# A change to a kernel

A Trainium2 kernel in Tile for eight cores. Each change is traced through the code before it is run; then its result is given, and at the end why.

## The inputs

From the reference program:

~~~python
kernel_name = 'mk_adaln_ffn_d1_seqx_r2_428bd9'
~~~

The reference program's inputs, by name, type and shape, before any split over the cores:

~~~text
x: bfloat16 [32, 128, 2048]
cond_128: bfloat16 [32, 128]
L0_cond_W0: bfloat16 [128, 128]
L0_cond_b0: bfloat16 [128]
L0_cond_W1: bfloat16 [128, 128]
L0_cond_b1: bfloat16 [128]
L0_cond_W2: bfloat16 [128, 8]
L0_cond_b2: bfloat16 [8]
L0_cond_weight: bfloat16 [8, 128, 128, 1]
L0_cond_bias_k: bfloat16 [8, 128]
L0_ffn_W_base: bfloat16 [2048, 2048]
L0_ffn_b_base: bfloat16 [2048]
L0_ffn_W_router: bfloat16 [8, 2048]
L0_ffn_b_router: bfloat16 [8]
L0_ffn_lora_A: bfloat16 [8, 2048, 16]
L0_ffn_lora_B: bfloat16 [8, 16, 2048]
~~~

## The kernel

This version passes the check below.

~~~python
import concourse.bass as bass
import concourse.tile as tile
from concourse import mybir
from concourse.libnrt import PhysicalAddress, logical_to_physical_core_id, get_dma_mask_from_physical
BF = mybir.dt.bfloat16
F32 = mybir.dt.float32
ALU = mybir.AluOpType
ACT = mybir.ActivationFunctionType
AX = mybir.AxisListType
ET = mybir.EngineType
RANKS = [list(range(8))]
S8 = ("core_a", "core_b", "hbm")
def input_shard_spec():
    return {
        "x": (S8, None, None),
        "cond_128": (S8, None),
        "L0_ffn_W_base": (None, S8),
        "L0_ffn_W_router": (None, S8),
        "L0_ffn_lora_A": (None, S8, None),
    }
def kernel(tc, ins, outs):
    nc = tc.nc
    out = outs[0]
    x = ins["x"]
    W = ins["L0_ffn_W_base"]
    NB, P, D = 4, 128, 2048
    NK = 16
    NL = 136
    DEP = mybir.DependencyInfo(mybir.DependencyClass.Sync, mybir.DependencyReason.DATA)
    from contextlib import ExitStack
    es = ExitStack()
    cst = es.enter_context(tc.sbuf_pool(name="cst", bufs=1))
    big = es.enter_context(tc.sbuf_pool(name="big", bufs=1))
    wrk = es.enter_context(tc.sbuf_pool(name="wrk", bufs=2))
    wrk1 = es.enter_context(tc.sbuf_pool(name="wrk1", bufs=1))
    pacc = es.enter_context(tc.psum_pool(name="pacc", bufs=4))
    py = es.enter_context(tc.psum_pool(name="py", bufs=2))
    pl = es.enter_context(tc.psum_pool(name="pl", bufs=1))
    ms = ExitStack()
    ms.enter_context(tc.manual_schedule())
    ident = cst.tile([P, P], BF, name="ident")
    nc.gpsimd.memset(ident[:], 0.0)
    nc.gpsimd.affine_select(out=ident[:], in_=ident[:], compare_op=ALU.not_equal, fill=1.0, base=0, pattern=[[-1, P]], channel_multiplier=1)
    condT = cst.tile([P, NB], BF, name="condT")
    w0 = cst.tile([P, P], BF, name="w0")
    b0 = cst.tile([P, 1], BF, name="b0")
    w1 = cst.tile([P, P], BF, name="w1")
    b1 = cst.tile([P, 1], BF, name="b1")
    w2 = cst.tile([P, 8], BF, name="w2")
    b2 = cst.tile([P, 8], BF, name="b2")
    bks = cst.tile([P, P], BF, name="bks")
    br = cst.tile([P, 8], BF, name="br")
    wk = cst.tile([P, 8, P], BF, name="wk")
    wr = cst.tile([8, 256], BF, name="wr")
    lb = cst.tile([P, D], BF, name="lb")
    bb = cst.tile([P, D], BF, name="bb")
    wn_all = big.tile([P, 16, 256], BF, name="wn_all")
    wn = [wn_all[:, a0:a0 + n, :] for a0, n in ((0, 2), (2, 2), (4, 4), (8, 4), (12, 4))]
    xb = [big.tile([P, D], BF, name=f"x{b}") for b in range(NB)]
    WID = (256, 256 + NL, 512, 512, 512)
    OFF = (0, 256, 512, 1024, 1536)
    send_all = big.tile([P, 2 * sum(WID)], BF, name="send_all")
    send = [send_all[:, 2 * sum(WID[:i]):2 * sum(WID[:i + 1])].rearrange("p (k c) -> p k c", k=2) for i in range(5)]
    WT = [big.tile([P, NK, w], BF, name=f"WT{i}") for i, w in enumerate(WID)]
    def load_wn(i):
        n = 128 * (2, 2, 4, 4, 4)[i]
        return nc.sync.dma_start(out=wn[i], in_=W[OFF[i]:OFF[i] + n, :].rearrange("(a p) d -> p a d", p=P))
    nc.gpsimd.dma_start(out=b1[:], in_=ins["L0_cond_b1"][:].rearrange("(p o) -> p o", o=1))
    nc.gpsimd.dma_start(out=w2[:], in_=ins["L0_cond_W2"][:, :])
    nc.gpsimd.dma_start(out=b2[:], in_=ins["L0_cond_b2"][:].rearrange("(o k) -> o k", o=1).to_broadcast([P, 8]))
    nc.sync.dma_start(out=condT[:], in_=ins["cond_128"][:, :].rearrange("b e -> e b"), allow_slow_non_contiguous=True)
    nc.scalar.dma_start(out=w0[:], in_=ins["L0_cond_W0"][:, :])
    nc.sync.dma_start(out=b0[:], in_=ins["L0_cond_b0"][:].rearrange("(p o) -> p o", o=1))
    nc.scalar.dma_start(out=w1[:], in_=ins["L0_cond_W1"][:, :])
    load_wn(0)
    nc.sync.dma_start(out=wk[:], in_=ins["L0_cond_weight"][:, :, :, :].rearrange("k o i u -> (k o i u)").rearrange("(p l i) -> p l i", p=P, l=8))
    nc.sync.dma_start(out=xb[0][:], in_=x[0, :, :])
    load_wn(1)
    bbr = cst.tile([P, D], BF, name="bbr")
    nc.sync.dma_start(out=bbr[0:1, :], in_=ins["L0_ffn_b_base"][:].rearrange("(o k) -> o k", o=1))
    cc_stack = ExitStack()
    NSLOT = 6
    st = big.tile([P, NSLOT, 7, 512], BF, name="st")
    cc = cc_stack.enter_context(tc.collective(replica_groups=RANKS, shared_outs=[t[:] for t in WT] + [st[:]], sems=5 + 20 + 16 + 2 + 5))
    nc.gpsimd.dma_start(
        out=bks[:],
        in_=ins["L0_cond_bias_k"][:, :].unsqueeze(1).to_broadcast([8, 16, P]),
    )
    nc.gpsimd.dma_start(out=wr[:], in_=ins["L0_ffn_W_router"][:, :])
    nc.gpsimd.dma_start(out=br[:], in_=ins["L0_ffn_b_router"][:].rearrange("(o k) -> o k", o=1).to_broadcast([P, 8]))
    body(tc, nc, ins, out, locals())
    ms.close()
    es.close()
def body(tc, nc, ins, out, env):
    from types import SimpleNamespace
    e = SimpleNamespace(**env)
    NB, P, D, NK, NL = e.NB, e.P, e.D, e.NK, e.NL
    cst, big, wrk, pacc, py, pl = e.cst, e.big, e.wrk, e.pacc, e.py, e.pl
    ident, wn, send, WT, xb, WID, OFF = e.ident, e.wn, e.send, e.WT, e.xb, e.WID, e.OFF
    zc = cst.tile([P, 1], F32, name="zc")
    nc.vector.memset(zc[:], 0.0)
    gd = cst.tile([P, 1], F32, name="gd")
    nc.scalar.activation(gd[:], zc[:], ACT.Gelu)
    one0 = cst.tile([P, P], BF, name="one0")
    nc.vector.memset(one0[:], 0.0)
    nc.vector.memset(one0[0:1, :], 1.0)
    ones8 = cst.tile([P, 8], F32, name="ones8")
    nc.vector.memset(ones8[:], 1.0)
    invk = cst.tile([P, 8], F32, name="invk")
    for k in range(8):
        nc.vector.memset(invk[:, k:k + 1], 1.0 / (k + 1))
    m16 = cst.tile([P, 16], F32, name="m16")
    nc.vector.tensor_reduce(out=m16[:], in_=ident[:].rearrange("p (k s) -> p s k", k=8), axis=AX.X, op=ALU.add)
    sel = cst.tile([P, 8], F32, name="sel")
    nc.vector.tensor_reduce(out=sel[:], in_=ident[:].rearrange("p (k s) -> p k s", k=8), axis=AX.X, op=ALU.add)
    def transpose_piece(i, evac):
        n = (2, 2, 4, 4, 4)[i]
        last = None
        pt = pacc.tile([P, 2, 512], BF, tag="acc", name="pt")
        for kk in range(2):
            for a in range(n):
                nc.tensor.transpose(pt[:, kk, a * P:(a + 1) * P], wn[i][:, a, kk * P:(kk + 1) * P], ident[:])
        dst = send[i][:, :, 0:n * P]
        if evac == "dve":
            last = nc.vector.tensor_copy(out=dst, in_=pt[:, :, 0:n * P])
        else:
            last = nc.scalar.copy(dst, pt[:, :, 0:n * P])
        return last
    cc_state = {}
    def held(dma, on):
        tc.add_manual_dep(dma.ins, on.ins.name, e.DEP, reason="keep the queue free for the gather")
    b0f = cst.tile([P, 1], F32, name="b0f")
    nc.vector.tensor_copy(out=b0f[:], in_=e.b0[:])
    b1f = cst.tile([P, 1], F32, name="b1f")
    nc.vector.tensor_copy(out=b1f[:], in_=e.b1[:])
    pwm = py.tile([P, P], F32, tag="py", name="pwm")
    def warm(n):
        for _ in range(n):
            nc.tensor.matmul(pwm[:], lhsT=one0[:], rhs=one0[:], start=True, stop=True)
    p1 = pl.tile([P, NB], F32, tag="lr", name="p1")
    nc.tensor.matmul(p1[:], lhsT=e.w0[:], rhs=e.condT[:], start=True, stop=True)
    h1 = cst.tile([P, NB], BF, name="h1")
    nc.scalar.activation(h1[:], p1[:], ACT.Gelu, bias=b0f[:])
    ev0 = transpose_piece(0, "dve")
    held(nc.sync.dma_start(out=xb[1][:], in_=e.x[1, :, :]), ev0)
    for kk in range(2):
        nc.sync.dma_start(
            out=send[1][:, kk, 256:384].rearrange("p (e r) -> p e r", e=8),
            in_=ins["L0_ffn_lora_A"][:, kk * P:(kk + 1) * P, :].rearrange("e p r -> p e r"),
        )
    nc.sync.dma_start(out=xb[2][:], in_=e.x[2, :, :])
    p2 = pl.tile([P, NB], F32, tag="rt", name="p2")
    nc.tensor.matmul(p2[:], lhsT=e.w1[:], rhs=h1[:], start=True, stop=True)
    h2 = cst.tile([P, NB], BF, name="h2")
    nc.scalar.activation(h2[:], p2[:], ACT.Gelu, bias=b1f[:])
    p3 = pl.tile([P, NB, 8], F32, tag="lr", name="p3")
    for b in range(NB):
        nc.tensor.matmul(p3[:, b, :], lhsT=h2[:, b:b + 1].to_broadcast([P, P]), rhs=e.w2[:], start=True, stop=True)
    warm(18)
    z = cst.tile([P, NB, 8], F32, name="z")
    nc.vector.tensor_tensor(out=z[:], in0=p3[:], in1=e.b2[:].unsqueeze(1).to_broadcast([P, NB, 8]), op=ALU.add)
    mx = cst.tile([P, NB], F32, name="mx")
    nc.vector.tensor_reduce(out=mx[:], in_=z[:], axis=AX.X, op=ALU.max)
    nc.vector.tensor_tensor(out=z[:], in0=z[:], in1=mx[:].unsqueeze(2).to_broadcast([P, NB, 8]), op=ALU.subtract)
    ex = cst.tile([P, NB, 8], F32, name="ex")
    nc.scalar.activation(ex[:], z[:], ACT.Exp)
    exs = cst.tile([P, NB, 8], F32, name="exs")
    nc.vector.tensor_tensor(out=exs[:], in0=ex[:], in1=sel[:].unsqueeze(1).to_broadcast([P, NB, 8]), op=ALU.mult)
    exo = cst.tile([P, NB], F32, name="exo")
    nc.vector.tensor_reduce(out=exo[:], in_=exs[:], axis=AX.X, op=ALU.add)
    am = cst.tile([P, NB, 16], BF, name="am")
    nc.vector.tensor_tensor(
        out=am[:], in0=exo[:].unsqueeze(2).to_broadcast([P, NB, 16]),
        in1=m16[:].unsqueeze(1).to_broadcast([P, NB, 16]), op=ALU.mult,
    )
    ssum = cst.tile([P, NB], F32, name="ssum")
    nc.vector.tensor_reduce(out=ssum[:], in_=ex[:], axis=AX.X, op=ALU.add)
    rs = cst.tile([P, NB], F32, name="rs")
    nc.vector.reciprocal(rs[:], ssum[:])
    pagg = pacc.tile([P, 8, NB, 16], F32, tag="acc", name="pagg")
    for l in range(8):
        nc.tensor.matmul(pagg[:, l, :, :].rearrange("p b s -> p (b s)"), lhsT=e.wk[:, l, :], rhs=am[:].rearrange("p b s -> p (b s)"), start=True, stop=True)
    pab = pacc.tile([P, NB, P], F32, tag="acc", name="pab")
    for b in range(NB):
        nc.tensor.matmul(pab[:, b, :], lhsT=am[:, b, 0:1].to_broadcast([P, P]), rhs=e.bks[:], start=True, stop=True)
    agg = [cst.tile([P, P], BF, name=f"agg{b}") for b in range(NB)]
    aggb = [cst.tile([P, P], BF, name=f"aggb{b}") for b in range(NB)]
    for b in range(NB):
        nc.vector.tensor_scalar(
            out=agg[b][:].rearrange("p (s l) -> p s l", l=8), in0=pagg[:, :, b, :].rearrange("p l s -> p s l"),
            scalar1=rs[:, b:b + 1], scalar2=None, op0=ALU.mult,
        )
        nc.scalar.activation(aggb[b][:], pab[:, b, :], ACT.Copy, scale=rs[:, b:b + 1])
    yT = [big.tile([P, NK, P], BF, name=f"yT{b}") for b in range(NB)]
    def y_group(b, g, act=False, pool=None):
        pk = (pool or py).tile([P, 4, P], F32, tag=("acc" if pool else "py"), name="pk")
        for q in range(4):
            k = 4 * g + q
            if act:
                nc.tensor.matmul(pk[:, q, :], lhsT=one0[:], rhs=aggb[b][:], start=True, stop=False)
            nc.tensor.matmul(pk[:, q, :], lhsT=xb[b][:, k * P:(k + 1) * P], rhs=agg[b][:], start=not act, stop=True)
        dst = yT[b][:, 4 * g:4 * g + 4, :]
        if act:
            nc.scalar.copy(dst, pk[:])
        else:
            nc.vector.tensor_tensor(out=dst, in0=pk[:], in1=aggb[b][:].unsqueeze(1).to_broadcast([P, 4, P]), op=ALU.add)
    def ys(b, at):
        return {k: (lambda g=g: y_group(b, g)) for k, g in at.items()}
    def add_residual(b, c0, c1, acc):
        return nc.vector.tensor_tensor(out=xb[b][:, c0:c1], in0=acc, in1=xb[b][:, c0:c1], op=ALU.add)
    def add_bias(b):
        nc.gpsimd.tensor_tensor(out=xb[b][:], in0=xb[b][:], in1=e.bb[:], op=ALU.add)
    def main_first(b, at={}):
        acc = pacc.tile([P, 512], F32, tag="acc", name="acc")
        for k in range(NK):
            if k in at:
                at[k]()
            nc.tensor.matmul(acc[:, 0:256], lhsT=yT[b][:, k, :], rhs=WT[0][:, k, :], start=(k == 0), stop=(k == NK - 1))
        return acc
    cc = e.cc
    def gather(i):
        inc = cc.remote_dma_broadcast_einops(
            WT[i][:].rearrange("p (r k) c -> p r (k c)", r=8),
            send[i].rearrange("p k c -> p (k c)"),
            remote_sem=cc.sems[i], repeat="R p f -> S p R f", local_sem=cc.sems[43 + i],
        )
        cc.wait_inc(cc.sems[i], inc, acquire=[WT[i][:]])
    whT = cst.tile([P, NB, P], BF, name="whT")
    def sparsemax(b, plr):
        zz = wrk.tile([P, 8], F32, name="zz")
        nc.vector.tensor_tensor(out=zz[:], in0=plr[:, 128:136], in1=e.br[:], op=ALU.add)
        so = wrk.tile([P, 8], F32, name="so")
        nc.vector.max(so[:], zz[:])
        cs = wrk.tile([P, 8], F32, name="cs")
        nc.vector.tensor_tensor_scan(cs[:], ones8[:], so[:], -1.0, ALU.mult, ALU.add)
        nc.vector.tensor_tensor(out=cs[:], in0=cs[:], in1=invk[:], op=ALU.mult)
        tau = wrk.tile([P, 1], F32, name="tau")
        nc.vector.tensor_reduce(out=tau[:], in_=cs[:], axis=AX.X, op=ALU.max)
        nc.vector.tensor_scalar(out=zz[:], in0=zz[:], scalar1=tau[:], scalar2=0.0, op0=ALU.subtract, op1=ALU.max)
        wh = wrk.tile([P, 8, 16], BF, name="wh")
        nc.vector.tensor_tensor(
            out=wh[:], in0=plr[:, 0:128].rearrange("p (e r) -> p e r", e=8),
            in1=zz[:].unsqueeze(2).to_broadcast([P, 8, 16]), op=ALU.mult,
        )
        return wh
    def wht(b, wh):
        pw = py.tile([P, P], BF, tag="py", name="pw")
        nc.tensor.transpose(pw[:], wh[:].rearrange("p e r -> p (e r)"), ident[:])
        nc.scalar.copy(whT[:, b, :], pw[:])
    def finish_first(b, acc):
        nc.tensor.matmul(acc[:, 256:512], lhsT=whT[:, b, :], rhs=e.lb[:, 256:512], start=False, stop=True)
        nc.tensor.matmul(acc[:, 0:256], lhsT=whT[:, b, :], rhs=e.lb[:, 0:256], start=True, stop=True)
        add_residual(b, 0, 512, acc[:])
    def sent(i):
        cc.wait_inc(
            cc.sems[43 + i], nc.gpsimd.remote_dma_broadcast_local_sem_inc,
            acquire_for_writing=[send[i]], block_collective=True,
        )
    HK = NK // 2
    wt1f = WT[1][:].rearrange("p k c -> p (k c)")
    tA = [
        WT[0][:].rearrange("p k c -> p (k c)").rearrange("p (k c) -> p k c", k=HK),
        wt1f[:, 0:4096].rearrange("p (k c) -> p k c", k=HK),
        WT[3][:, 0:HK, :],
        e.wn_all[:].rearrange("p a c -> p (a c)").rearrange("p (k c) -> p k c", k=HK),
    ]
    tB = [
        wt1f[:, 4096:6144].rearrange("p (k c) -> p k c", k=HK),
        e.send_all[:, 0:2048].rearrange("p (k c) -> p k c", k=HK),
        WT[4][:, 0:HK, 256:512],
        e.bbr[:].rearrange("p (k c) -> p k c", k=HK),
    ]
    def sub(dst, a, b):
        nc.vector.tensor_tensor(out=dst, in0=a, in1=b, op=ALU.subtract)
    class Cols:
        def __init__(self, o0, w, n0, n1, t, name):
            self.o0, self.w, self.t = o0, w, t
            self.b11, self.b21 = n0[:, 0:HK, :], n0[:, HK:NK, :]
            self.b12, self.b22 = n1[:, 0:HK, :], n1[:, HK:NK, :]
            self.lbd = cst.tile([P, w], BF, name="lbd" + name)
        def combine(self, i):
            t = self.t
            if i == 0:
                sub(t[0], self.b12, self.b11)
            elif i == 1:
                sub(t[1], self.b22, t[0])
            elif i == 2:
                sub(t[2], self.b22, self.b12)
            else:
                sub(t[3], self.b21, t[1])
                sub(self.lbd[:], e.lb[:, self.o0:self.o0 + self.w], e.lb[:, self.o0 + self.w:self.o0 + 2 * self.w])
    class Rows:
        def __init__(self, ba, bc):
            self.ba, self.bc = ba, bc
            self.a11, self.a12 = yT[ba][:, 0:HK, :], yT[ba][:, HK:NK, :]
            self.a21, self.a22 = yT[bc][:, 0:HK, :], yT[bc][:, HK:NK, :]
            s1, s2, s4 = [big.tile([P, HK, P], BF, name=f"s{i}{ba}") for i in (1, 2, 4)]
            self.s = [s1[:], s2[:], self.a21, s4[:]]
        def combine(self, *which):
            s = self.s
            for i in which:
                if i == 0:
                    nc.vector.tensor_tensor(out=s[0], in0=self.a21, in1=self.a22, op=ALU.add)
                else:
                    sub(s[i], *((s[0], self.a11), (self.a11, self.a21), (self.a12, s[1]))[i - 1])
    class Super:
        def __init__(self, rows, cols):
            self.r, self.c, self.w = rows, cols, cols.w
            self.bank = {}
            self.hooks = {}
        def prod(self, i, lhs, rhs, lora=None):
            w = self.w
            acc = pacc.tile([P, 512], F32, tag="acc", name="acc")
            self.bank[i] = acc[:, 0:w]
            for k in range(HK):
                for f in self.hooks.pop((i, k), ()):
                    f()
                nc.tensor.matmul(acc[:, 0:w], lhsT=lhs[:, k, :], rhs=rhs[:, k, :], start=(k == 0), stop=(lora is None and k == HK - 1))
            if lora is not None:
                nc.tensor.matmul(acc[:, 0:w], lhsT=whT[:, lora[0], :], rhs=lora[1], start=False, stop=True)
        def tmp(self, name):
            t = (e.wrk1 if name in ("t12", "t22") else wrk).tile([P, 512], F32, name=name)
            return t[:, 0:self.w]
        def cut(self, row, col):
            o0 = self.c.o0 + col * self.w
            return ((self.r.ba, self.r.bc)[row], o0, o0 + self.w)
        def xs(self, row, col):
            b, o0, o1 = self.cut(row, col)
            return xb[b][:, o0:o1]
        def lb(self, col):
            o0 = self.c.o0 + col * self.w
            return e.lb[:, o0:o0 + self.w]
        def add(self, dst, a, b):
            nc.vector.tensor_tensor(out=dst, in0=a, in1=b, op=ALU.add)
        def p1(self):
            self.prod(1, self.r.a11, self.c.b11)
            self.u = self.tmp("u")
            nc.scalar.copy(self.u, self.bank[1])
            self.t11 = self.tmp("t11")
            self.add(self.t11, self.u, self.xs(0, 0))
        def p2(self):
            self.prod(2, self.r.a12, self.c.b21, (self.r.ba, self.lb(0)))
            self.add(self.xs(0, 0), self.bank[2], self.t11)
        def p6(self):
            self.prod(6, self.r.s[1], self.c.t[1])
            self.add(self.u, self.bank[6], self.u)
            self.t12 = self.tmp("t12")
            self.add(self.t12, self.u, self.xs(0, 1))
        def p5(self):
            self.prod(5, self.r.s[0], self.c.t[0])
            self.add(self.t12, self.bank[5], self.t12)
            self.t22 = self.tmp("t22")
            self.add(self.t22, self.bank[5], self.xs(1, 1))
        def p7(self):
            self.prod(7, self.r.s[2], self.c.t[2], (self.r.bc, self.lb(1)))
            self.add(self.u, self.bank[7], self.u)
            self.add(self.xs(1, 1), self.t22, self.u)
            self.add(self.u, self.u, self.xs(1, 0))
        def p4(self):
            self.prod(4, self.r.a22, self.c.t[3], (self.r.bc, self.c.lbd[:]))
            self.add(self.xs(1, 0), self.bank[4], self.u)
        def p3(self):
            self.prod(3, self.r.s[3], self.c.b22, (self.r.ba, self.lb(1)))
            self.add(self.xs(0, 1), self.bank[3], self.t12)
    accs = {}
    whs = {}
    def main_second(b, at={}):
        acc = pacc.tile([P, 512], F32, tag="acc", name="acc")
        plr = pl.tile([P, NL], F32, tag=("lr", "rt")[b % 2], name="plr")
        for k in range(NK):
            if k in at:
                at[k]()
            nc.tensor.matmul(acc[:, 256:512], lhsT=yT[b][:, k, :], rhs=WT[1][:, k, 0:256], start=(k == 0), stop=False)
            nc.tensor.matmul(plr[:], lhsT=yT[b][:, k, :], rhs=WT[1][:, k, 256:392], start=(k == 0), stop=(k == NK - 1))
        accs[b] = acc
        whs[b] = sparsemax(b, plr)
    def first(b, at={}):
        acc = main_first(b, at)
        return add_residual(b, 0, 256, acc[:, 0:256])
    def lora_steps(b, k0, k1):
        return {k0: lambda: wht(b, whs[b]), k1: lambda: finish_first(b, accs[b])}
    def plan_of(cuts):
        plan = []
        unit = at = 0
        for cut in cuts:
            w = cut[2] - cut[1]
            plan.append((*cut, unit, at, at + w))
            at += w
            if at == 512:
                unit, at = unit + 1, 0
        return plan
    def exchange(plan, i0, i1, local):
        st = e.st
        arrive, credit = cc.sems[5:25], cc.sems[25:41]
        units = plan[-1][3] + 1
        for arm in tc.SwitchCoreId([ET.Pool, ET.SP], n=128):
            rank = arm.logical % 8
            base = arm.logical - rank
            phys0 = logical_to_physical_core_id(base)
            p0 = PhysicalAddress.from_phys(phys0)
            peers = [logical_to_physical_core_id(base + r) for r in range(1, 8)]
            bits = [bin(get_dma_mask_from_physical(ph, phys0)).count("1") for ph in peers]
            sent = 0
            for i, (b, o0, o1, u, s0, s1) in enumerate(plan):
                if not i0 <= i < i1:
                    continue
                slot = u % e.NSLOT
                if rank == 0:
                    nc.sync.dma_start(out=out[b, :, o0:o1], in_=xb[b][:, o0:o1])
                    cc.wait_inc(arrive[i], sum(bits), acquire=[st[:, slot, :, s0:s1]])
                    nc.sync.dma_start(
                        out=out[:, :, o0:o1].rearrange("(r b) t o -> b t r o", b=NB)[b, :, 1:8, :],
                        in_=st[:, slot, :, s0:s1],
                    )
                    if s1 == 512 and u + e.NSLOT < units:
                        for r in range(1, 8):
                            pa = PhysicalAddress.from_phys(peers[r - 1])
                            mask = get_dma_mask_from_physical(phys0, peers[r - 1])
                            cc.remote_sem_update(
                                credit[u], pid=pa.pnc, routing_id=pa.rid, dma_engine_mask=mask & -mask,
                                release=[st[:, slot, r - 1, :]], local_sem=local,
                            )
                            sent += 1
                else:
                    if s0 == 0 and u >= e.NSLOT:
                        cc.wait_inc(credit[u - e.NSLOT], 1, block_collective=True)
                    cc.remote_dma(
                        st[:, slot, rank - 1, s0:s1], xb[b][:, o0:o1], remote_sem=arrive[i],
                        pid=p0.pnc, routing_id=p0.rid,
                        dma_engine_mask=get_dma_mask_from_physical(peers[rank - 1], phys0),
                        local_sem=local,
                    )
                    sent += bits[rank - 1]
            if sent and local is not None:
                cc.wait_inc(local, sent, block_collective=True)
    gather(0)
    ev1 = transpose_piece(1, "act")
    pwr = pl.tile([P, 2, 8], BF, tag="rt", name="pwr")
    for kk in range(2):
        nc.tensor.transpose(pwr[:, kk, :], e.wr[:, kk * P:(kk + 1) * P], ident[0:8, 0:8])
    nc.scalar.copy(send[1][:, :, 384:392], pwr[:])
    y_group(0, 0)
    y_group(0, 1, True)
    y_group(0, 2, False, pacc)
    y_group(0, 3, True, pacc)
    for q in range(4):
        pb = (pacc, py)[q % 2].tile([P, 512], F32, tag=("acc", "py")[q % 2], name="pb")
        nc.tensor.matmul(pb[:], lhsT=one0[0:1, :], rhs=e.bbr[0:1, q * 512:(q + 1) * 512], start=True, stop=True)
        nc.scalar.copy(e.bb[:, q * 512:(q + 1) * 512], pb[:])
    r0 = first(0, ys(1, {10: 0, 13: 1}))
    held(nc.sync.dma_start(out=xb[3][:], in_=e.x[3, :, :]), r0)
    for i in range(2, 5):
        e.load_wn(i)
    nc.sync.dma_start(out=e.lb[:], in_=ins["L0_ffn_lora_B"][:, :, :].rearrange("e r o -> (e r) o"))
    gather(1)
    add_bias(0)
    first(1, {**ys(1, {0: 2, 4: 3}), **ys(2, {10: 0, 13: 1})})
    add_bias(1)
    first(2, ys(2, {0: 2, 4: 3}))
    add_bias(2)
    r01, r23 = Rows(0, 1), Rows(2, 3)
    cA = Cols(512, 512, WT[2][:], WT[3][:], tA, "A")
    cB = Cols(1536, 256, WT[4][:, :, 0:256], WT[4][:, :, 256:512], tB, "B")
    main_second(0)
    r01.combine(0, 1, 3)
    y_group(3, 0)
    transpose_piece(2, "act")
    gather(2)
    y_group(3, 1)
    transpose_piece(3, "dve")
    gather(3)
    y_group(3, 2)
    transpose_piece(4, "act")
    add_bias(3)
    first(3, ys(3, {2: 3}))
    main_second(1, lora_steps(0, 2, 8))
    r23.combine(0, 1)
    main_second(2, lora_steps(1, 11, 15))
    A01, A23, B01, B23 = Super(r01, cA), Super(r23, cA), Super(r01, cB), Super(r23, cB)
    plan = plan_of(
        [(b, 0, 512) for b in range(NB)]
        + [A01.cut(0, 0), A23.cut(0, 0), A01.cut(1, 1), A01.cut(1, 0), A01.cut(0, 1)]
        + [A23.cut(1, 1), A23.cut(1, 0), A23.cut(0, 1)]
        + [t.cut(*rc) for t in (B01, B23) for rc in ((0, 0), (1, 1), (1, 0), (0, 1))]
    )
    for i in range(3):
        sent(i)
    exchange(plan, 0, 2, None)
    gather(4)
    cA.combine(0)
    main_second(3, lora_steps(2, 11, 15))
    r23.combine(3)
    steps3 = lora_steps(3, 5, 7)
    A01.hooks = {(1, k): [f] for k, f in steps3.items()}
    A01.p1()
    r01.combine(2)
    A23.p1()
    A01.p2()
    cA.combine(1)
    A23.p2()
    cA.combine(2)
    cA.combine(3)
    A01.p6()
    A01.p5()
    A01.p7()
    r23.combine(2)
    A01.p4()
    A01.p3()
    cB.combine(0)
    A23.p6()
    cB.combine(1)
    A23.p5()
    A23.p7()
    cB.combine(2)
    A23.p4()
    cB.combine(3)
    A23.p3()
    for t in (B01, B23):
        t.p1()
        t.p6()
        t.p2()
        t.p5()
        t.p7()
        t.p4()
        t.p3()
    exchange(plan, 2, len(plan), cc.sems[42])
    for i in (3, 4):
        sent(i)
    e.cc_stack.close()
~~~

## The check

Each version is built for the chip and then run in the instruction-level simulator with its race detector on. The run must end, and the outputs must be finite and agree with the reference within bounds. A version can fail by a data race, a semaphore race, a deadlock, NaN or inf, wrong values, a read of memory that it has not written, or a refusal by the build. The simulator fills memory that was never written with NaN and refuses most reads of bytes that still belong to an earlier tile. Tile gives a tile its slot at its first write; tiles of one tag take their slots in the order in which the code first writes them, while other ready work may be reordered; a deadlock over slots is found when the kernel is built. The race detector takes semaphore waits and drains, with what follows from them, as order. Queue order serves between TensorE's matmuls and transposes, except in the row-tile case below; on another engine it does not order a compute instruction's write after an earlier compute instruction's read, whatever the distance. It also counts as data races, when nothing orders them, two engines on one PSUM bank and 32-partition quadrant, reads included; two matmuls from different row tiles of one tiling mode into one bank and quadrant; and two Pool instructions in which different Q7 cores both read or both write the same 16 partitions, the cores being counted from each operand's start partition. A wait on an engine's compute instruction covers its earlier compute instructions. Most reads of SBUF or PSUM bytes last written under another tensor's name are refused, padding included.

## Change 1, to the kernel above

~~~diff
--- before.py
+++ after.py
@@ -81,7 +81,7 @@
     cc_stack = ExitStack()
     NSLOT = 6
     st = big.tile([P, NSLOT, 7, 512], BF, name="st")
-    cc = cc_stack.enter_context(tc.collective(replica_groups=RANKS, shared_outs=[t[:] for t in WT] + [st[:]], sems=5 + 20 + 16 + 2 + 5))
+    cc = cc_stack.enter_context(tc.collective(replica_groups=RANKS, shared_outs=[t[:] for t in WT] + [st[:]], sems=32))
     nc.gpsimd.dma_start(
         out=bks[:],
         in_=ins["L0_cond_bias_k"][:, :].unsqueeze(1).to_broadcast([8, 16, P]),
@@ -222,7 +222,7 @@
         inc = cc.remote_dma_broadcast_einops(
             WT[i][:].rearrange("p (r k) c -> p r (k c)", r=8),
             send[i].rearrange("p k c -> p (k c)"),
-            remote_sem=cc.sems[i], repeat="R p f -> S p R f", local_sem=cc.sems[43 + i],
+            remote_sem=cc.sems[i], repeat="R p f -> S p R f", local_sem=cc.sems[27 + i],
         )
         cc.wait_inc(cc.sems[i], inc, acquire=[WT[i][:]])
     whT = cst.tile([P, NB, P], BF, name="whT")
@@ -253,7 +253,7 @@
         add_residual(b, 0, 512, acc[:])
     def sent(i):
         cc.wait_inc(
-            cc.sems[43 + i], nc.gpsimd.remote_dma_broadcast_local_sem_inc,
+            cc.sems[27 + i], nc.gpsimd.remote_dma_broadcast_local_sem_inc,
             acquire_for_writing=[send[i]], block_collective=True,
         )
     HK = NK // 2
@@ -344,11 +344,11 @@
         def p6(self):
             self.prod(6, self.r.s[1], self.c.t[1])
             self.add(self.u, self.bank[6], self.u)
-            self.t12 = self.tmp("t12")
-            self.add(self.t12, self.u, self.xs(0, 1))
+            self.add(self.t12, self.t12, self.u)
         def p5(self):
             self.prod(5, self.r.s[0], self.c.t[0])
-            self.add(self.t12, self.bank[5], self.t12)
+            self.t12 = self.tmp("t12")
+            self.add(self.t12, self.bank[5], self.xs(0, 1))
             self.t22 = self.tmp("t22")
             self.add(self.t22, self.bank[5], self.xs(1, 1))
         def p7(self):
@@ -391,7 +391,7 @@
         return plan
     def exchange(plan, i0, i1, local):
         st = e.st
-        arrive, credit = cc.sems[5:25], cc.sems[25:41]
+        arrive, credit = cc.sems[5:25], cc.sems[25]
         units = plan[-1][3] + 1
         for arm in tc.SwitchCoreId([ET.Pool, ET.SP], n=128):
             rank = arm.logical % 8
@@ -400,7 +400,16 @@
             p0 = PhysicalAddress.from_phys(phys0)
             peers = [logical_to_physical_core_id(base + r) for r in range(1, 8)]
             bits = [bin(get_dma_mask_from_physical(ph, phys0)).count("1") for ph in peers]
-            sent = 0
+            sent = 0 if rank == 0 else i0 * bits[rank - 1]
+            def give(v):
+                for r in range(1, 8):
+                    pa = PhysicalAddress.from_phys(peers[r - 1])
+                    mask = get_dma_mask_from_physical(phys0, peers[r - 1])
+                    cc.remote_sem_update(
+                        credit, pid=pa.pnc, routing_id=pa.rid, dma_engine_mask=mask & -mask,
+                        release=[st[:, v % e.NSLOT, r - 1, :]], local_sem=local,
+                    )
+                return 7
             for i, (b, o0, o1, u, s0, s1) in enumerate(plan):
                 if not i0 <= i < i1:
                     continue
@@ -412,18 +421,13 @@
                         out=out[:, :, o0:o1].rearrange("(r b) t o -> b t r o", b=NB)[b, :, 1:8, :],
                         in_=st[:, slot, :, s0:s1],
                     )
-                    if s1 == 512 and u + e.NSLOT < units:
-                        for r in range(1, 8):
-                            pa = PhysicalAddress.from_phys(peers[r - 1])
-                            mask = get_dma_mask_from_physical(phys0, peers[r - 1])
-                            cc.remote_sem_update(
-                                credit[u], pid=pa.pnc, routing_id=pa.rid, dma_engine_mask=mask & -mask,
-                                release=[st[:, slot, r - 1, :]], local_sem=local,
-                            )
-                            sent += 1
+                    if i0:
+                        for v in (range(u + 1) if i == i0 else [u]):
+                            if s1 == 512 and v + e.NSLOT < units:
+                                sent += give(v)
                 else:
                     if s0 == 0 and u >= e.NSLOT:
-                        cc.wait_inc(credit[u - e.NSLOT], 1, block_collective=True)
+                        cc.wait_inc(credit, 1, block_collective=True)
                     cc.remote_dma(
                         st[:, slot, rank - 1, s0:s1], xb[b][:, o0:o1], remote_sem=arrive[i],
                         pid=p0.pnc, routing_id=p0.rid,
@@ -431,7 +435,7 @@
                         local_sem=local,
                     )
                     sent += bits[rank - 1]
-            if sent and local is not None:
+            if i1 == len(plan):
                 cc.wait_inc(local, sent, block_collective=True)
     gather(0)
     ev1 = transpose_piece(1, "act")
@@ -461,8 +465,8 @@
     r01, r23 = Rows(0, 1), Rows(2, 3)
     cA = Cols(512, 512, WT[2][:], WT[3][:], tA, "A")
     cB = Cols(1536, 256, WT[4][:, :, 0:256], WT[4][:, :, 256:512], tB, "B")
+    r01.combine(0, 1, 3)
     main_second(0)
-    r01.combine(0, 1, 3)
     y_group(3, 0)
     transpose_piece(2, "act")
     gather(2)
@@ -471,11 +475,10 @@
     gather(3)
     y_group(3, 2)
     transpose_piece(4, "act")
+    first(3, ys(3, {2: 3}))
     add_bias(3)
-    first(3, ys(3, {2: 3}))
     main_second(1, lora_steps(0, 2, 8))
     r23.combine(0, 1)
-    main_second(2, lora_steps(1, 11, 15))
     A01, A23, B01, B23 = Super(r01, cA), Super(r23, cA), Super(r01, cB), Super(r23, cB)
     plan = plan_of(
         [(b, 0, 512) for b in range(NB)]
@@ -483,15 +486,16 @@
         + [A23.cut(1, 1), A23.cut(1, 0), A23.cut(0, 1)]
         + [t.cut(*rc) for t in (B01, B23) for rc in ((0, 0), (1, 1), (1, 0), (0, 1))]
     )
+    exchange(plan, 0, 1, cc.sems[26])
+    gather(4)
     for i in range(3):
         sent(i)
-    exchange(plan, 0, 2, None)
-    gather(4)
+    main_second(2, lora_steps(1, 11, 15))
     cA.combine(0)
     main_second(3, lora_steps(2, 11, 15))
     r23.combine(3)
-    steps3 = lora_steps(3, 5, 7)
-    A01.hooks = {(1, k): [f] for k, f in steps3.items()}
+    steps3 = lora_steps(3, 1, 5)
+    A23.hooks = {(1, k): [f] for k, f in steps3.items()}
     A01.p1()
     r01.combine(2)
     A23.p1()
@@ -500,16 +504,16 @@
     A23.p2()
     cA.combine(2)
     cA.combine(3)
+    A01.p5()
     A01.p6()
-    A01.p5()
     A01.p7()
     r23.combine(2)
     A01.p4()
     A01.p3()
     cB.combine(0)
+    A23.p5()
+    cB.combine(1)
     A23.p6()
-    cB.combine(1)
-    A23.p5()
     A23.p7()
     cB.combine(2)
     A23.p4()
@@ -517,13 +521,13 @@
     A23.p3()
     for t in (B01, B23):
         t.p1()
+        t.p5()
+        t.p2()
         t.p6()
-        t.p2()
-        t.p5()
         t.p7()
         t.p4()
         t.p3()
-    exchange(plan, 2, len(plan), cc.sems[42])
+    exchange(plan, 1, len(plan), cc.sems[26])
     for i in (3, 4):
         sent(i)
     e.cc_stack.close()
~~~

### Trace

**Step 1. The hunks, in order.**
- Semaphore pool: 48 becomes 32.
- `gather` and `sent`: local semaphores move from `sems[43 + i]` to `sems[27 + i]`.
- `p6`/`p5`: `t12` (tag in `wrk1`, bufs=1) is first written in `p5`; `p6` adds `u` to it in place.
- `exchange`: `credit` turns from a slice of 16 semaphores into `cc.sems[25]`. `sent` starts at `i0 * bits` for workers. `give(v)` issues credits, none when `i0 == 0`. The final wait runs only when `i1 == len(plan)`.
- `r01.combine(0, 1, 3)` goes before `main_second(0)`; `first(3)` before `add_bias(3)`.
- `exchange(plan, 0, 1, sems[26])`, `gather(4)` and `sent(0..2)` now precede `main_second(2)`; the last exchange is `1..20`.
- `steps3` hooks move to `A23`; `p5` precedes `p6` everywhere.

**Step 2. Semaphore indices.** Gathers use 0..4, `arrive` 5..24, credit 25, local 26, gather local 27..31. The highest index is 31 of 32. The plan has 4 + 8 + 8 = 20 cuts, which fits `cc.sems[5:25]`. No overlap exists.

**Step 3. `p5` before `p6`.** Do the sums hold? `p1` sets `u = bank1`. `p5` sets `t12 = bank5 + xs(0,1)` and `t22 = bank5 + xs(1,1)`. `p6` sets `u = bank6 + u`, then `t12 = t12 + u`. Previously `t12` was u + xs + bank5, the same terms. `p5` reads `s[0]` and `t[0]`; `cA.combine(0)` and `r23.combine(0, 1)` come earlier, and `cB.combine(0)` precedes the B blocks. `xs(0, 1)` is overwritten only in `p3`. Each add takes at most one tensor input from PSUM, as a VectorE instruction requires.

**Step 4. Slots.** `t12` and `t22` have one slot each. A01 last reads `t12` in `A01.p3()`, and the next first write is in `A23.p5()`, later in the code. B01 follows `A23.p3()`, and B23 follows `B01.p3`. `u` and `t11` have two slots; A01's are dead before `B01.p1`. For `pacc` (4 slots), `accs[3]` now lives across `A01.p1` and into `A23.p1`: three accumulators at most, and the A01 bank is freed by `nc.scalar.copy(self.u, self.bank[1])`. No slot cycle arises.

**Step 5. Hooks on A23.** Keys (1, 1) and (1, 5) lie under HK = 8 and are popped in `A23.prod(1)`. `whs[3]` comes from `main_second(3)`. The first reader of `whT[:, 3, :]` outside the hook is `A23.p7` (`self.r.bc` = 3), which is later. `A01` reads rows 0 and 1, and `A23.p2` reads row 2, written in `main_second(3)`. `xb[3][:, 0:512]` is finished before the last exchange.

**Step 6. Moved combines and bias.** `r01.combine(0, 1, 3)` reads `yT[0]` and `yT[1]`, complete after `first(1, ...)`; it writes only s tiles. `first(3, ys(3, {2: 3}))` reads `xb[3]` as lhsT in `y_group(3, 3)`, and now does so before the bias is added, which is the ordering used for rows 0 to 2. Adding the residual and the bias commutes apart from bf16 rounding.

**Step 7. Early exchange and `sent`.** Plan entry 0 sends `xb[0][:, 0:512]`. `finish_first(0, ...)` runs in `main_second(1, lora_steps(0, 2, 8))`, before the exchange, and no later line writes those columns. Rank 0 waits on `arrive[0]`, which needs no part of `gather(4)`. `sent(0..2)` still precedes `cB.combine(1)`, which writes `send_all[:, 0:2048]`, spanning sends 0 to 2 (offsets 0, 512, 1296, up to 2320).

**Step 8. Local count.** Worker, first exchange: `bits` increments on semaphore 26, no wait. Second: `sent = 1 * bits`, then 19 sends, giving 20 · bits. Rank 0: seven per credited unit. The only wait on 26 asks for the whole total, so order among these increments does not matter.

**Step 9. Credit count.** Units: 4 + 8 full-width cuts give 0..11, and eight half cuts give 12..15, so 16 units. Rank 0 at i = 1 has u = 1: `range(2)` gives v = 0 and v = 1. Then i = 2..9 give v = 2..9; v = 10 fails 10 + 6 < 16. Ten credits per worker. Workers wait once at each of units 6..15: ten waits. Unit 1 needs no credit, so rank 0 reaches its first `give`. The totals agree and there is no starvation.

**Step 10. Which increment meets which wait?** Before, `credit[u - e.NSLOT]` received exactly one increment and one wait. Now every increment for a worker lands on `cc.sems[25]`. At i = 1, rank 0 issues `give(0)` with `release=[st[:, 0, r - 1, :]]` and directly afterwards `give(1)` with `release=[st[:, 1, r - 1, :]]`. Worker r at unit 6 executes `cc.wait_inc(credit, 1, ...)`, a first level of 1, and then writes slot 0.

Does anything hold `give(1)` until the first credit has landed or been consumed? The lines show none. `local` is waited on only at the end, and the worker sends nothing back between the two. The next `give(2)` depends on `arrive[2]`, which workers send without waiting for any credit (units 1..5). So up to six increments, v = 0..5, can be in flight before the worker passes its first wait, and level 1 can be met by any of them.

**Step 11. Is there an order that saves it?** Both updates use `mask & -mask`, one DMA engine, the same for every v. The Trainium skill's DMA page states that semaphore increments are strongly ordered writes on an SDMA engine, which would favour in-order landing on the chip. The same page warns that two DMAs in flight sharing one semaphore let one wait be met by the other's increments, and asks for one semaphore per in-flight slot. The check takes semaphore waits and drains, with what follows from them, as order, and the queue order it grants between TensorE's matmuls and transposes does not reach these increments. Under that rule the increments for v = 0 and v = 1 are unordered, so the wait of 1 can be met by different increments. Whether `remote_sem_update` carries a further internal order cannot be told from the printed lines.

**Step 12. Weighing.** Arithmetic, slots, counts and aliasing close. The one open fault is the shared credit semaphore, present on every schedule because nothing gates a second credit on the first. The forecast is a semaphore race on `cc.sems[25]`. The remaining doubt is that the one-sender, one-engine stream of increments may count as ordered, in which case the version would pass.

Verdict before the run: it fails with a semaphore race (chance of passing: 40 in 100).

### Result

The version failed with a semaphore race.

~~~text
concourse.bass_interp.WorkerRaceCondition: Worker process crashed during simulation: 3 (exit code 1), 4 (exit code 1), 6 (exit code 1), 7 (exit code 1), 8 (exit code 1)
Worker 3 raised bass_rust.SemaphoreRace: core 0 (I-1395) increments semaphore 126:collective_25_88 from 1 to 2 and is ordered neither after Pool (I-1547)'s wait for it >= 1 nor after core 0 (I-1388) (incremented it to 1), which that wait counted: on hardware it may land first and be what that wait saw instead.
(The other workers' errors are in this exception's `raised`, and on stderr.)
~~~

## Trying a fix

Step 10 found it: core 0's I-1388 and I-1395 are likely give(0) and give(1), both on cc.sems[25]; worker 3's Pool wait I-1547 for at least 1 can count either. Each of the ten credited units needs its own semaphore, as before the change.

~~~diff
--- before.py
+++ after.py
@@ -82,5 +82,5 @@
     NSLOT = 6
     st = big.tile([P, NSLOT, 7, 512], BF, name="st")
-    cc = cc_stack.enter_context(tc.collective(replica_groups=RANKS, shared_outs=[t[:] for t in WT] + [st[:]], sems=32))
+    cc = cc_stack.enter_context(tc.collective(replica_groups=RANKS, shared_outs=[t[:] for t in WT] + [st[:]], sems=42))
     nc.gpsimd.dma_start(
         out=bks[:],
@@ -392,5 +392,5 @@
     def exchange(plan, i0, i1, local):
         st = e.st
-        arrive, credit = cc.sems[5:25], cc.sems[25]
+        arrive, credit = cc.sems[5:25], cc.sems[32:42]
         units = plan[-1][3] + 1
         for arm in tc.SwitchCoreId([ET.Pool, ET.SP], n=128):
@@ -407,5 +407,5 @@
                     mask = get_dma_mask_from_physical(phys0, peers[r - 1])
                     cc.remote_sem_update(
-                        credit, pid=pa.pnc, routing_id=pa.rid, dma_engine_mask=mask & -mask,
+                        credit[v], pid=pa.pnc, routing_id=pa.rid, dma_engine_mask=mask & -mask,
                         release=[st[:, v % e.NSLOT, r - 1, :]], local_sem=local,
                     )
@@ -428,5 +428,5 @@
                 else:
                     if s0 == 0 and u >= e.NSLOT:
-                        cc.wait_inc(credit, 1, block_collective=True)
+                        cc.wait_inc(credit[u - e.NSLOT], 1, block_collective=True)
                     cc.remote_dma(
                         st[:, slot, rank - 1, s0:s1], xb[b][:, o0:o1], remote_sem=arrive[i],
~~~

Units 0 to 9 each give one increment on credit[v], and units 6 to 15 each wait for one on credit[u - e.NSLOT], so no wait can count another unit's credit. Indices 32 to 41 overlap nothing, and 42 semaphores stay below the original 48. The shared local semaphore 26 has one wait for its whole total. The remaining risk is a fault in the moved exchange or the hooks that the first failure hid. Chance of passing: 87 in 100.

The patched version passed the check.

The run confirms that ten credit semaphores, one per credited unit, end the race, and that no second fault lay behind it in the check; the patched version was not run on a chip. It quiets the check without adding a wait: the same credits go out in the same order, and the fault it removes is likely one that only the checker sees. Ten semaphores are enough, but the text before the run was too strict in saying that each credited unit needs its own. By the printed lines, units v and v + 6 could likely share one (not run), since rank 0 gives credit v + 6 only after `arrive` for that unit, which the worker sends after its wait for credit v. It gives up the single credit semaphore and the pool of 32. `cc.sems[25]` now stands idle, so the pool of 42 holds one more than the program uses. The other hunks passed together, none tested alone.

## Why change 1 failed

The deciding rule comes from the message and from the detector's settled behaviour: a remote increment that is ordered neither after the wait nor after the increments that the wait counted is reported. Before the change, `credit[u]` gave the semaphore of each credited unit one increment and one wait at every worker, so no other increment could meet that wait.

On a chip only the checker objects: rank 0 issues the credits in unit order, so a count of k likely means the first k slots were already released, whichever increment lands first (not run).

The trace in hindsight. The forecast was right. Step 10 decided it, and step 9 holds: ten credits and ten waits, so no starvation. Step 11 left open whether `remote_sem_update` carries a further internal order; the message shows that the detector sees none, even with one `mask & -mask` engine for every `v`. The 40 in 100 rested on that doubt. The patched version keeps the reordered `p5`/`p6`, the moved combine and the accumulated `sent`, and it passed with them.

To carry over. When per-slot credit semaphores are merged into one counter, check that each later remote increment is ordered after the wait that the earlier one was meant to satisfy, or after that earlier increment, not only that the totals agree.
